# A change to a kernel

A Trainium2 kernel in Tile for eight cores. Each change is traced through the code before it is run; then its result is given, and at the end why.

## The inputs

From the reference program:

~~~python
kernel_name = 'mk_adaln_d1_jaxref_r4_a59ed6'
~~~

The reference program's inputs, by name, type and shape, before any split over the cores:

~~~text
L0_attn_x: bfloat16 [1, 2048, 1024]
L0_attn_A_log: bfloat16 [1024, 16]
L0_attn_D: bfloat16 [1024]
L0_attn_x_proj_w: bfloat16 [64, 1024]
L0_attn_dt_proj_w: bfloat16 [1024, 32]
L0_attn_dt_proj_b: bfloat16 [1024]
L0_ffn_gate_w: bfloat16 [2752, 1024]
L0_ffn_up_w: bfloat16 [2752, 1024]
L0_ffn_down_w: bfloat16 [1024, 2752]
L0_ffn_gate_a: bfloat16 [16, 1024]
L0_ffn_gate_b: bfloat16 [2752, 16]
L0_ffn_up_a: bfloat16 [16, 1024]
L0_ffn_up_b: bfloat16 [2752, 16]
L0_ffn_down_a: bfloat16 [16, 2752]
L0_ffn_down_b: bfloat16 [1024, 16]
L0_c: bfloat16 [1, 1024]
L0_wmod: bfloat16 [1024, 6144]
~~~

## The kernel

This version passes the check below.

~~~python
import concourse.bass as bass
import concourse.tile as tile
from concourse import mybir
from concourse.masks import make_identity
BF = mybir.dt.bfloat16
F32 = mybir.dt.float32
ALU = mybir.AluOpType
ACT = mybir.ActivationFunctionType
AX = mybir.AxisListType
GROUPS = [list(range(8))]
MESH = ("core_a", "core_b", "hbm")
D = 1024
NT = 2048
NS = 16
HO = 344
HS = [128, 128, 88]
EPS = 1e-5
CHUNKS = [512, 512, 512, 256, 256]
DVE_HC = (6, 7, 14, 15)
def input_shard_spec():
    return {
        "L0_attn_A_log": (MESH, None),
        "L0_attn_D": (MESH,),
        "L0_attn_dt_proj_w": (MESH, None),
        "L0_attn_dt_proj_b": (MESH,),
        "L0_ffn_gate_w": (MESH, None),
        "L0_ffn_up_w": (MESH, None),
        "L0_ffn_gate_b": (MESH, None),
        "L0_ffn_up_b": (MESH, None),
        "L0_ffn_down_w": (None, MESH),
        "L0_ffn_down_a": (None, MESH),
    }
def kernel(tc, ins, outs):
    nc = tc.nc
    pid = nc.partition_id()
    x = ins["L0_attn_x"]
    wmod = ins["L0_wmod"]
    out = outs[0]
    cst = tc.tile_pool(name="cst", bufs=1)
    scn = tc.tile_pool(name="scn", bufs=2)
    psp = tc.tile_pool(name="psp", bufs=1, space=bass.MemoryType.PSUM)
    with cst as cst, scn as scn, psp as psp:
        ident = cst.tile([128, 128], BF, name="ident")
        onec = cst.tile([128, 1], BF, name="onec")
        mhalf = cst.tile([128, 1], F32, name="mhalf")
        hn = cst.tile([128, NS, 512], BF, name="hn")
        hTo = cst.tile([128, NT], BF, name="hTo")
        xcol = cst.tile([128, 16, 128], BF, name="xcol")
        dt = cst.tile([128, NT], F32, name="dt")
        Aneg = cst.tile([128, NS], F32, name="Aneg")
        dtb = cst.tile([128, 1], F32, name="dtb")
        gao = cst.tile([128, 1], F32, name="gao")
        sbo = cst.tile([128, 1], F32, name="sbo")
        cbo = cst.tile([128, 1], F32, name="cbo")
        BT = cst.tile([128, 16, NS], BF, name="BT")
        dgD = cst.tile([128, 128], BF, name="dgD")
        Er = cst.tile([128, D], BF, name="Er")
        gT = cst.tile([128, 8, HO], BF, name="gT")
        uT = cst.tile([128, 8, HO], BF, name="uT")
        dT = cst.tile([128, 3, D], BF, name="dT")
        bc_dram = nc.dram_tensor("bc_dram", [16, 8, 256], BF)
        pro_cm = tc.tile_pool(name="pro", bufs=1)
        pro = pro_cm.__enter__()
        cT = pro.tile([128, 8], BF, name="cT")
        nc.sync.dma_start(out=cT[:], in_=ins["L0_c"][0, :].rearrange("(p k) -> p k", p=128))
        xn = pro.tile([128, 2, D], BF, name="xn")
        for a in range(2):
            nc.sync.dma_start(out=xn[:, a, :], in_=x[0, bass.ds(pid * 256 + 128 * a, 128), :])
        wm = pro.tile([128, 8, 256], BF, name="wm")
        nc.scalar.dma_start(out=wm[:], in_=wmod[:, bass.ds(pid * 256, 256)].rearrange("(p k) c -> p k c", p=128))
        wx = pro.tile([64, D], BF, name="wx")
        nc.sync.dma_start(out=wx[:], in_=ins["L0_attn_x_proj_w"][:, :])
        wg = pro.tile([128, 4, 8, 128], BF, name="wg")
        for j in range(1):
            nc.scalar.dma_start(out=wg[:, j], in_=wmod[:, bass.ds(pid * 128 + 2048 + 1024 * j, 128)].rearrange("(p k) c -> p k c", p=128))
        al = pro.tile([128, NS], BF, name="al")
        dd = pro.tile([128, 1], BF, name="dd")
        dw = pro.tile([128, 32], BF, name="dw")
        db_ = pro.tile([128, 1], BF, name="db_")
        nc.gpsimd.dma_start(out=dw[:], in_=ins["L0_attn_dt_proj_w"][:, :])
        nc.gpsimd.dma_start(out=db_[:], in_=ins["L0_attn_dt_proj_b"][:].rearrange("(p o) -> p o", o=1))
        nc.gpsimd.dma_start(out=al[:], in_=ins["L0_attn_A_log"][:, :])
        nc.gpsimd.dma_start(out=dd[:], in_=ins["L0_attn_D"][:].rearrange("(p o) -> p o", o=1))
        make_identity(nc, ident[:])
        nc.vector.memset(onec[:], 1.0 / 1024)
        nc.vector.memset(mhalf[:], -0.5)
        th = pro.tile([128, 8], F32, name="th")
        sc = pro.tile([128, 8], BF, name="sc")
        nc.scalar.activation(th[:], cT[:], ACT.Tanh, scale=0.5)
        nc.vector.tensor_scalar(th[:], th[:], 0.5, 0.5, ALU.mult, ALU.add)
        nc.vector.tensor_tensor(sc[:], th[:], cT[:], ALU.mult)
        mp = psp.tile([128, 2], F32, name="mp", tag="sm")
        for j in range(2):
            for k in range(8):
                nc.tensor.matmul(mp[:, j:j + 1], wm[:, k, 128 * j:128 * j + 128], sc[:, k:k + 1], start=(k == 0), stop=(k == 7))
        ms = pro.tile([128, 2], F32, name="ms")
        nc.vector.tensor_copy(ms[:], mp[:])
        mg = pro.tile([128, 8, 2], F32, name="mg")
        with tc.collective(replica_groups=GROUPS, shared_outs=[mg[:]], sems=1) as cc:
            inc = cc.remote_dma_broadcast_einops(mg[:], ms[:], remote_sem=cc.sems[0], repeat="R p f -> S p R f")
            cc.wait_inc(cc.sems[0], inc, acquire=[mg[:]])
        xh = pro.tile([128, 2, D], BF, name="xh")
        xhT = pro.tile([128, 8, 256], BF, name="xhT")
        for a in range(2):
            st = pro.tile([128, 2, 6], F32, name="st", tag="st", bufs=2)
            mv = pro.tile([128, 2], F32, name="mv", tag="mv", bufs=2)
            rs = pro.tile([128, 1], F32, name="rs", tag="rs", bufs=2)
            for q in range(2):
                nc.vector.bn_stats(st[:, q, :], xn[:, a, 512 * q:512 * q + 512])
            nc.vector.bn_aggr(mv[:], st[:])
            nc.vector.tensor_scalar(rs[:], mv[:, 1:2], EPS, None, ALU.add)
            nc.gpsimd.tensor_tensor(rs[:], rs[:], mhalf[:], ALU.pow)
            nc.vector.tensor_scalar(xh[:, a, :], xn[:, a, :], mv[:, 0:1], rs[:], ALU.subtract, ALU.mult)
        for k2 in range(4):
            hp = psp.tile([128, 2, 2, 128], BF, name="hp", tag="gu", bufs=3)
            for k in range(2):
                for a in range(2):
                    nc.tensor.transpose(hp[:, k, a, :], xh[:, a, 256 * k2 + 128 * k:256 * k2 + 128 * k + 128], ident[:])
            dst = xhT[:, 2 * k2:2 * k2 + 2, :]
            src = hp[:].rearrange("p k a t -> p k (a t)")
            if k2 % 2 == 0:
                nc.vector.tensor_copy(dst, src)
            else:
                nc.scalar.copy(dst, src)
        xhTo = pro.tile([128, 8, 256], BF, name="xhTo")
        with tc.collective(replica_groups=GROUPS, shared_outs=[xhTo[:]], sems=1, stream="a") as cc:
            inc = cc.remote_dma_broadcast_einops(xhTo[:], xhT[:], remote_sem=cc.sems[0], rearrange="R p S f -> S p R f")
            cc.wait_inc(cc.sems[0], inc, acquire=[xhTo[:]])
        wxT = pro.tile([128, 8, 64], BF, name="wxT")
        wxp = psp.tile([128, 8, 64], BF, name="wxp", tag="gu", bufs=3)
        for k in range(8):
            nc.tensor.transpose(wxp[:, k, :], wx[:, 128 * k:128 * k + 128], ident[0:64, 0:64])
        nc.scalar.copy(wxT[:], wxp[:])
        dwp = psp.tile([32, 128], BF, name="dwp", tag="gu", bufs=3)
        nc.tensor.transpose(dwp[:], dw[:], ident[:])
        dwT = pro.tile([32, 128], BF, name="dwT")
        nc.scalar.copy(dwT[:], dwp[:])
        nc.scalar.activation(Aneg[:], al[:], ACT.Exp)
        nc.gpsimd.tensor_scalar(Aneg[:], Aneg[:], -1.0, None, ALU.mult)
        nc.gpsimd.tensor_copy(dtb[:], db_[:])
        mall = mg[:].rearrange("p r j -> p (r j)")
        ca1 = pro.tile([128, 8], F32, name="ca1")
        sab = pro.tile([128, 8], BF, name="sab")
        nc.vector.tensor_scalar(ca1[:], mall[:, 8:16], 1.0, None, ALU.add)
        nc.vector.tensor_copy(sab[:], mall[:, 0:8])
        wxs = pro.tile([128, 8, 64], BF, name="wxs")
        nc.vector.tensor_tensor(wxs[:], wxT[:], ca1[:].rearrange("p k -> p k ()").to_broadcast([128, 8, 64]), ALU.mult)
        xb = psp.tile([64, 1], F32, name="xb", tag="sm")
        for k in range(8):
            nc.tensor.matmul(xb[:], wxT[:, k, :], sab[:, k:k + 1], start=(k == 0), stop=(k == 7))
        xbs = pro.tile([64, 1], F32, name="xbs")
        nc.vector.tensor_copy(xbs[:], xb[:])
        xpp = psp.tile([64, 256], F32, name="xpp", tag="gu", bufs=3)
        for k in range(8):
            nc.tensor.matmul(xpp[:], wxs[:, k, :], xhT[:, k, :], start=(k == 0), stop=(k == 7))
        xps = pro.tile([64, 256], BF, name="xps")
        nc.scalar.activation(xps[:], xpp[:], ACT.Identity, bias=xbs[:])
        xpd = pro.tile([48, 8, 256], BF, name="xpd")
        with tc.collective(replica_groups=GROUPS, shared_outs=[xpd[:], bc_dram[:]], sems=2, stream="b") as cc:
            inc = cc.remote_dma_broadcast_einops(xpd[:], xps[0:48, :], remote_sem=cc.sems[0], repeat="R p f -> S p R f")
            inc2 = cc.remote_dma_broadcast_einops(bc_dram[:], xps[48:64, :], remote_sem=cc.sems[1], repeat="R p f -> S p R f")
            cc.wait_inc(cc.sems[0], inc, acquire=[xpd[:]])
            cc.wait_inc(cc.sems[1], inc2, acquire=[bc_dram[:]])
        def clamp(dst, src, n, half):
            sg = pro.tile([128, 8], F32, name="sg", tag="sg", bufs=2)
            nc.vector.tensor_scalar(sg[:, :n], src, 0.0, None, ALU.is_ge)
            nc.vector.tensor_scalar(sg[:, :n], sg[:, :n], 2.0 * half, -1.0 * half, ALU.mult, ALU.add)
            ng = pro.tile([128, 8], F32, name="ng", tag="ng", bufs=2)
            nc.vector.tensor_scalar(ng[:, :n], src, -1.0, 0.25, ALU.mult, ALU.max)
            nc.vector.tensor_tensor(dst, src, ng[:, :n], ALU.max)
            nc.vector.tensor_tensor(dst, dst, sg[:, :n], ALU.mult)
        gp_ = psp.tile([128, 1], F32, name="gap", tag="sm")
        for k in range(8):
            nc.tensor.matmul(gp_[:], wg[:, 0, k, :], sc[:, k:k + 1], start=(k == 0), stop=(k == 7))
        gas = pro.tile([128, 1], F32, name="gas")
        nc.vector.tensor_copy(gas[:], gp_[:])
        clamp(gao[:], gas[:], 1, 1.0)
        gaD = pro.tile([128, 1], F32, name="gaD")
        nc.vector.tensor_tensor(gaD[:], gao[:], dd[:], ALU.mult)
        nc.vector.tensor_scalar(dgD[:], ident[:], gaD[:], None, ALU.mult)
        sao = pro.tile([128, 2], F32, name="sao")
        nc.vector.tensor_copy(sao[:, 0:1], mall[:, bass.ds(pid, 1)])
        nc.vector.tensor_scalar(sao[:, 1:2], mall[:, bass.ds(pid + 8, 1)], 1.0, None, ALU.add)
        xf = xhTo[:].rearrange("p r t -> p (r t)")
        for q in range(4):
            nc.vector.tensor_scalar(hTo[:, 512 * q:512 * q + 512], xf[:, 512 * q:512 * q + 512], sao[:, 1:2], sao[:, 0:1], ALU.mult, ALU.add)
        xd = xpd[:].rearrange("p r t -> p (r t)")
        for q in range(2):
            btp = psp.tile([128, 8, NS], BF, name="btp", tag="sm")
            for b in range(8):
                t_ = (8 * q + b) * 128
                nc.tensor.transpose(btp[:, b, :], xd[32:48, t_:t_ + 128], ident[32:48, 32:48])
            nc.vector.tensor_copy(BT[:, 8 * q:8 * q + 8, :], btp[:])
        for q in range(4):
            dp = psp.tile([128, 512], F32, name="dp", tag="gu", bufs=3)
            nc.tensor.matmul(dp[:], dwT[:], xd[0:32, 512 * q:512 * q + 512], start=True, stop=True)
            nc.scalar.activation(dt[:, 512 * q:512 * q + 512], dp[:], ACT.Softplus, bias=dtb[:])
        bcv = bc_dram[:].rearrange("k r t -> k (r t)")
        NCH = len(CHUNKS)
        T0 = [sum(CHUNKS[:c]) for c in range(NCH)]
        events = []
        state = {"ffn": None}
        def at(t, fn):
            events.append((t, len(events), fn))
        def run_until(t):
            while events:
                events.sort(key=lambda e: (e[0], e[1]))
                if events[0][0] > t:
                    return
                events.pop(0)[2]()
        us, uts, dgs, cts, ans, hcs, zs = {}, {}, {}, {}, {}, {}, {}
        def load_c(c, q):
            t0, T = T0[c], CHUNKS[c]
            ct = scn.tile([128, 4, 512], BF, name="Ct", tag="Ct", bufs=4)
            nc.sync.dma_start(out=ct[:, :, :T], in_=bcv[4 * q:4 * q + 4, t0:t0 + T].rearrange("n t -> () n t").to_broadcast([128, 4, T]))
            cts[c, q] = ct
        def make_u(c):
            t0, T = T0[c], CHUNKS[c]
            u = scn.tile([128, 512], BF, name="u", tag="u")
            nc.vector.scalar_tensor_tensor(u[:, :T], dt[:, t0:t0 + T], gao[:], hTo[:, t0:t0 + T], ALU.mult, ALU.mult)
            us[c] = u
        def make_ut(c):
            nb = CHUNKS[c] // 128
            utp = psp.tile([128, 4, 128], BF, name="utp", tag="sm")
            for b in range(nb):
                nc.tensor.transpose(utp[:, b, :], us[c][:, 128 * b:128 * b + 128], ident[:])
            ut = scn.tile([128, 4, 128], BF, name="ut", tag="ut")
            nc.scalar.copy(ut[:, :nb], utp[:, :nb])
            uts[c] = ut
        def make_dg(c, b):
            db = scn.tile([128, NS, 128], BF, name="db", tag="db", bufs=8)
            nc.gpsimd.affine_select(out=db[:], in_=BT[:, T0[c] // 128 + b, :].rearrange("p n -> p n ()").to_broadcast([128, NS, 128]), pattern=[[0, NS], [-1, 128]], base=0, channel_multiplier=1, compare_op=ALU.is_equal, fill=0.0)
            dgs[c, b] = db
        def exp_(c, n):
            t0, T = T0[c], CHUNKS[c]
            an = scn.tile([128, 512], F32, name="an", tag="an", bufs=5)
            nc.scalar.activation(an[:, :T], dt[:, t0:t0 + T], ACT.Exp, scale=Aneg[:, n:n + 1])
            ans[c, n] = an
        bps = {}
        def mul_b(c, n):
            nb = CHUNKS[c] // 128
            bp = psp.tile([128, 512], F32, name="bp", tag="b", bufs=3)
            for b in range(nb):
                nc.tensor.matmul(bp[:, 128 * b:128 * b + 128], uts[c][:, b, :], dgs[c, b][:, n, :], start=True, stop=True, skip_group_check=True)
            bps[c, n] = bp
        def scan_(c, n):
            T = CHUNKS[c]
            init = hn[:, n, CHUNKS[c - 1] - 1:CHUNKS[c - 1]] if c else 0.0
            nc.vector.tensor_tensor_scan(hn[:, n, :T], ans[c, n][:, :T], bps[c, n][:, :T], init, ALU.mult, ALU.add)
        def mul_c(c, n):
            T = CHUNKS[c]
            ct = cts[c, n // 4]
            if n in DVE_HC:
                if n % 2:
                    hc = scn.tile([128, 2, 512], BF, name="hcv", tag="hcv", bufs=2)
                    nc.vector.tensor_tensor(hc[:, :, :T], hn[:, n - 1:n + 1, :T], ct[:, n % 4 - 1:n % 4 + 1, :T], ALU.mult)
                    hcs[c, n - 1], hcs[c, n] = hc[:, 0, :T], hc[:, 1, :T]
            else:
                hc = scn.tile([128, 512], BF, name="hc", tag="hc", bufs=6)
                nc.gpsimd.tensor_tensor(hc[:, :T], hn[:, n, :T], ct[:, n % 4, :T], ALU.mult)
                hcs[c, n] = hc[:, :T]
        def sum_z(c, n):
            t0, T = T0[c], CHUNKS[c]
            nb = T // 128
            if n == 0:
                zs[c] = psp.tile([128, 512], F32, name="z", tag="z", bufs=1)
            z = zs[c]
            nc.tensor.matmul(z[:, :T], ident[:], hcs[c, n], start=(n == 0), stop=False, skip_group_check=True)
            if n == NS - 1:
                nc.tensor.matmul(z[:, :T], dgD[:], hTo[:, t0:t0 + T], start=False, stop=False, skip_group_check=True)
                for b in range(nb):
                    nc.tensor.matmul(z[:, 128 * b:128 * b + 128], xcol[:, t0 // 128 + b, :], ident[:], start=False, stop=(b == nb - 1), skip_group_check=True)
        def plan_ffn(c, now):
            ffn = state["ffn"]
            T = CHUNKS[c]
            t0 = T0[c]
            nb = T // 128
            f = T / 512
            z = zs[c]
            v = {}
            def stats():
                x1 = ffn.tile([128, 512], BF, name="x1", tag="x1", bufs=3)
                sq = ffn.tile([128, 512], BF, name="sq", tag="sq", bufs=1)
                nc.scalar.copy(x1[:, :T], z[:, :T])
                nc.scalar.activation(sq[:, :T], z[:, :T], ACT.Square)
                sp = psp.tile([128, 4, 2], F32, name="sp", tag="sm")
                for b in range(nb):
                    nc.tensor.matmul(sp[:, b, 0:1], x1[:, 128 * b:128 * b + 128], onec[:], start=True, stop=True, skip_group_check=True)
                    nc.tensor.matmul(sp[:, b, 1:2], sq[:, 128 * b:128 * b + 128], onec[:], start=True, stop=True, skip_group_check=True)
                v["x1"], v["sp"] = x1, sp
            def stats2():
                ss = ffn.tile([128, 4, 2], F32, name="ss", tag="ss", bufs=2)
                nc.vector.tensor_copy(ss[:, :nb], v["sp"][:, :nb])
                sg = ffn.tile([128, 64], F32, name="sg", tag="sg", bufs=2)
                sg = sg[:, :16 * nb].rearrange("p (r b f) -> p r b f", r=8, b=nb)
                with tc.collective(replica_groups=GROUPS, shared_outs=[sg], sems=1, stream="s") as cc:
                    inc = cc.remote_dma_broadcast_einops(sg, ss[:, :nb], remote_sem=cc.sems[0], repeat="R p b f -> S p R b f")
                    cc.wait_inc(cc.sems[0], inc, acquire=[sg])
                v["sg"] = sg
            def norm1():
                sr = ffn.tile([128, 4, 2], F32, name="sr", tag="sr", bufs=1)
                nc.vector.tensor_reduce(sr[:, :nb], v["sg"].rearrange("p r b f -> p b f r"), AX.X, ALU.add)
                m2 = ffn.tile([128, 4], F32, name="m2", tag="m2", bufs=1)
                nc.vector.tensor_tensor(m2[:, :nb], sr[:, :nb, 0], sr[:, :nb, 0], ALU.mult)
                rn = ffn.tile([128, 4], F32, name="rn", tag="rn", bufs=1)
                nc.vector.scalar_tensor_tensor(m2[:, :nb], sr[:, :nb, 1], EPS, m2[:, :nb], ALU.add, ALU.subtract)
                nc.gpsimd.tensor_tensor(rn[:, :nb], m2[:, :nb], mhalf[:].to_broadcast([128, nb]), ALU.pow)
                v["sr"], v["rn"] = sr, rn
            def norm2():
                sr, rn = v["sr"], v["rn"]
                rnb = ffn.tile([128, 2, 4], BF, name="rnb", tag="rnb", bufs=1)
                nc.vector.tensor_copy(rnb[:, 0, :nb], rn[:, :nb])
                nc.vector.scalar_tensor_tensor(rnb[:, 1, :nb], sr[:, :nb, 0], -1.0, rn[:, :nb], ALU.mult, ALU.mult)
                rb = psp.tile([128, 512], F32, name="rb", tag="gu", bufs=3)
                nb_ = psp.tile([128, 512], F32, name="nb", tag="gu", bufs=3)
                for j, ps in enumerate((rb, nb_)):
                    for b in range(nb):
                        nc.tensor.matmul(ps[:, 128 * b:128 * b + 128], rnb[:, j, b:b + 1].to_broadcast([128, 128]), ident[:], start=True, stop=True, skip_group_check=True)
                v["rb"], v["nb"] = rb, nb_
            def norm3():
                h2 = ffn.tile([128, 512], BF, name="h2", tag="h2", bufs=2)
                t1 = ffn.tile([128, 512], F32, name="t1", tag="t1", bufs=1)
                nc.vector.tensor_tensor(t1[:, :T], v["x1"][:, :T], v["rb"][:, :T], ALU.mult)
                nc.vector.tensor_tensor(t1[:, :T], t1[:, :T], v["nb"][:, :T], ALU.add)
                nc.scalar.activation(h2[:, :T], t1[:, :T], ACT.Identity, bias=sbo[:], scale=cbo[:])
                v["h2"] = h2
            def gather():
                ha = ffn.tile([128, 8 * 512], BF, name="ha", tag="ha", bufs=2)
                ha = ha[:, :8 * T].rearrange("p (r t) -> p r t", r=8)
                with tc.collective(replica_groups=GROUPS, shared_outs=[ha], sems=1, stream="h") as cc:
                    inc = cc.remote_dma_broadcast_einops(ha, v["h2"][:, :T], remote_sem=cc.sems[0], repeat="R p f -> S p R f")
                    cc.wait_inc(cc.sems[0], inc, acquire=[ha])
                v["ha"] = ha
                v["hid"] = ffn.tile([128, 3, 512], BF, name="hid", tag="hid", bufs=2)
            def mm(k3, W, key):
                m, c0 = HS[k3], 128 * k3
                ps = psp.tile([128, 512], F32, name="g" + key, tag="gu", bufs=3)
                for k in range(8):
                    nc.tensor.matmul(ps[:m, :T], W[:, k, c0:c0 + m], v["ha"][:, k, :], start=(k == 0), stop=(k == 7))
                v[key, k3] = ps
            def act_g(k3):
                m = HS[k3]
                tn = ffn.tile([128, 512], BF, name="tn", tag="tn", bufs=2)
                nc.scalar.activation(tn[:m, :T], v["g", k3][:m, :T], ACT.Tanh, scale=0.5)
                nc.vector.scalar_tensor_tensor(tn[:m, :T], tn[:m, :T], 1.0, v["g", k3][:m, :T], ALU.add, ALU.mult)
                v["t", k3] = tn
            def act_u(k3):
                m = HS[k3]
                uu = ffn.tile([128, 512], BF, name="uu", tag="uu", bufs=2)
                nc.scalar.copy(uu[:m, :T], v["u", k3][:m, :T])
                nc.vector.tensor_tensor(v["hid"][:m, k3, :T], v["t", k3][:m, :T], uu[:m, :T], ALU.mult)
            def down(b, hh):
                if b == 0 and hh == 0:
                    v["pt"] = ffn.tile([128, 4, D], BF, name="pt", tag="pt", bufs=2)
                dp = psp.tile([128, 512], F32, name="dpp", tag="gu", bufs=3)
                nc.tensor.matmul(dp[:], v["x1"][:, 128 * b:128 * b + 128], Er[:, 512 * hh:512 * hh + 512], start=True, stop=False)
                for k3 in range(3):
                    m = HS[k3]
                    nc.tensor.matmul(dp[:], v["hid"][:m, k3, 128 * b:128 * b + 128], dT[:m, k3, 512 * hh:512 * hh + 512], start=False, stop=(k3 == 2))
                v["d", b, hh] = dp
            def evac(b, hh):
                nc.scalar.copy(v["pt"][:, b, 512 * hh:512 * hh + 512], v["d", b, hh][:])
            def scatter():
                pt = v["pt"][:, :nb]
                ro = ffn.tile([16, 4, D], BF, name="ro", tag="ro", bufs=1)
                ro = ro[:, :nb]
                with tc.collective(replica_groups=GROUPS, shared_outs=[ro], shared_ins=[pt], sems=1, stream="r") as cc:
                    inc = cc.remote_dma_broadcast_einops(ro, pt, remote_sem=cc.sems[0], reduce="R (S i) b f -> S i b f", op=ALU.add)
                    cc.wait_inc(cc.sems[0], inc, acquire=[ro], acquire_for_writing=[pt])
                v["ro"] = ro
            def spread():
                og = ffn.tile([128, 4, D], BF, name="og", tag="og", bufs=1)
                og = og[:, :nb]
                with tc.collective(replica_groups=GROUPS, shared_outs=[og], sems=1, stream="o") as cc:
                    inc = cc.remote_dma_broadcast_einops(og, v["ro"], remote_sem=cc.sems[0], repeat="R i b f -> S (R i) b f")
                    cc.wait_inc(cc.sems[0], inc, acquire=[og])
                v["og"] = og
            def store():
                nc.sync.dma_start(out=out[0, t0:t0 + T, :].rearrange("(b p) d -> p b d", p=128), in_=v["og"])
            stats()
            at(now + 1.6, stats2)
            at(now + 5.0, norm1)
            at(now + 6.2, norm2)
            at(now + 7.2, norm3)
            at(now + 9.0, gather)
            t = max(now + 11.5 + 2.9 * f, state.get("pe", 0.0))
            q = 2.5 * f
            for k3 in range(3):
                at(t, lambda k3=k3: mm(k3, gT, "g"))
                at(t + q, lambda k3=k3: act_g(k3))
                at(t + q, lambda k3=k3: mm(k3, uT, "u"))
                at(t + 2 * q, lambda k3=k3: act_u(k3))
                t += 2 * q
            t += 1.2
            for b in range(nb):
                for hh in range(2):
                    at(t, lambda b=b, hh=hh: down(b, hh))
                    at(t + 1.3, lambda b=b, hh=hh: evac(b, hh))
                    t += 1.25
            state["pe"] = t
            t = max(t + 2.0, state.get("ro", 0.0))
            at(t, scatter)
            t += 2.5 + 5.8 * f
            t = max(t, state.get("og", 0.0))
            at(t, spread)
            state["ro"] = t + 0.1
            t += 2.0 + 2.9 * f
            at(t, store)
            state["og"] = t + 0.1
        p = {}
        def late_loads():
            p["raw"] = []
            p["la"] = []
            gub = p["gub"] = pro.tile([128, 2, 3, 16], BF, name="gub")
            for j, nm in enumerate(("gate", "up")):
                t = pro.tile([128, 3, D], BF, name="raw_" + nm)
                src = ins[f"L0_ffn_{nm}_w"]
                nc.sync.dma_start(out=t[:, 0:2], in_=src[0:256, :].rearrange("(k p) d -> p k d", p=128))
                nc.sync.dma_start(out=t[0:88, 2, :], in_=src[256:344, :])
                p["raw"].append(t)
                src = ins[f"L0_ffn_{nm}_b"]
                la = pro.tile([16, D], BF, name=f"la{j}")
                nc.sync.dma_start(out=gub[:, j, 0:2, :], in_=src[0:256, :].rearrange("(k p) r -> p k r", p=128))
                nc.sync.dma_start(out=gub[0:88, j, 2, :], in_=src[256:344, :])
                nc.sync.dma_start(out=la[:], in_=ins[f"L0_ffn_{nm}_a"][:, :])
                p["la"].append(la)
            for j in range(1, 4):
                nc.sync.dma_start(out=wg[:, j], in_=wmod[:, bass.ds(pid * 128 + 2048 + 1024 * j, 128)].rearrange("(p k) c -> p k c", p=128))
            rawd = p["rawd"] = pro.tile([128, 8, HO], BF, name="rawd")
            nc.sync.dma_start(out=rawd[:], in_=ins["L0_ffn_down_w"][:, :].rearrange("(k p) h -> p k h", p=128))
            lda = p["lda"] = pro.tile([16, HO], BF, name="lda")
            nc.sync.dma_start(out=lda[:], in_=ins["L0_ffn_down_a"][:, :])
            ldb = p["ldb"] = pro.tile([128, 8, 16], BF, name="ldb")
            nc.sync.dma_start(out=ldb[:], in_=ins["L0_ffn_down_b"][:, :].rearrange("(k p) r -> p k r", p=128))
            nc.sync.dma_start(out=xcol[:], in_=x[0, :, bass.ds(pid * 128, 128)].rearrange("(b p) d -> p b d", p=128))
        def lora_t():
            gbT = p["gbT"] = pro.tile([16, 2, HO], BF, name="gbT")
            bp = psp.tile([16, 2, 3, 128], BF, name="bpp", tag="sm")
            for j in range(2):
                for k in range(3):
                    m = HS[k]
                    nc.tensor.transpose(bp[:, j, k, :m], p["gub"][:m, j, k, :], ident[:m, :m])
            for j in range(2):
                nc.scalar.copy(gbT[:, j, :], bp[:, j].rearrange("p k t -> p (k t)")[:, :HO])
        def w_in(j, k):
            wp = psp.tile([128, 512], F32, name="wp", tag="gu", bufs=3)
            nc.tensor.matmul(wp[:, :HO], p["la"][j][:, 128 * k:128 * k + 128], p["gbT"][:, j, :], start=True, stop=False, skip_group_check=True)
            for h in range(3):
                m = HS[h]
                nc.tensor.matmul(wp[:, 128 * h:128 * h + m], p["raw"][j][:m, h, 128 * k:128 * k + 128], ident[:m, :m], start=False, stop=(h == 2), skip_group_check=True)
            p["w", j, k] = wp
        def w_in2(j, k):
            nc.scalar.copy((gT, uT)[j][:, k, :], p["w", j, k][:, :HO])
        def late_mod():
            lp = psp.tile([128, 3], F32, name="lp", tag="sm")
            for j in range(3):
                for k in range(8):
                    nc.tensor.matmul(lp[:, j:j + 1], wg[:, j + 1, k, :], sc[:, k:k + 1], start=(k == 0), stop=(k == 7))
            p["lp"] = lp
        def late_mod2():
            lms = pro.tile([128, 3], F32, name="lms")
            nc.vector.tensor_copy(lms[:], p["lp"][:])
            nc.vector.tensor_copy(sbo[:], lms[:, 0:1])
            nc.vector.tensor_scalar(cbo[:], lms[:, 1:2], 1.0, None, ALU.add)
            gbo = pro.tile([128, 1], F32, name="gbo")
            clamp(gbo[:], lms[:, 2:3], 1, 0.5)
            gba = p["gba"] = pro.tile([128, 8, 1], F32, name="gba")
            with tc.collective(replica_groups=GROUPS, shared_outs=[gba[:]], sems=1, stream="c") as cc:
                inc = cc.remote_dma_broadcast_einops(gba[:], gbo[:], remote_sem=cc.sems[0], repeat="R p f -> S p R f")
                cc.wait_inc(cc.sems[0], inc, acquire=[gba[:]])
        def late_mod3():
            dgb = p["dgb"] = pro.tile([128, 8, 128], BF, name="dgb")
            for k in range(8):
                nc.vector.tensor_scalar(dgb[:, k, :], ident[:], p["gba"][:, k, :], None, ALU.mult)
            dbT = p["dbT"] = pro.tile([16, 8, 128], BF, name="dbT")
            for q in range(2):
                dbp = psp.tile([16, 4, 128], F32, name="dbp", tag="gu", bufs=3)
                for k in range(4):
                    nc.tensor.matmul(dbp[:, k, :], p["ldb"][:, 4 * q + k, :], dgb[:, 4 * q + k, :], start=True, stop=True, skip_group_check=True)
                nc.scalar.copy(dbT[:, 4 * q:4 * q + 4, :], dbp[:])
        def w_out(h, q):
            m = HS[h]
            wp = psp.tile([128, 512], F32, name="wp2", tag="gu", bufs=3)
            nc.tensor.matmul(wp[:m, :], p["lda"][:, 128 * h:128 * h + m], p["dbT"][:, 4 * q:4 * q + 4, :].rearrange("p k t -> p (k t)"), start=True, stop=False, skip_group_check=True)
            for k in range(4):
                nc.tensor.matmul(wp[:m, 128 * k:128 * k + 128], p["rawd"][:, 4 * q + k, 128 * h:128 * h + m], p["dgb"][:, 4 * q + k, :], start=False, stop=(k == 3), skip_group_check=True)
            p["wd", h, q] = wp
        def w_out2(h, q):
            m = HS[h]
            nc.scalar.copy(dT[:m, h, 512 * q:512 * q + 512], p["wd", h, q][:m, :])
        def plan_prep():
            late_loads()
            at(12.0, lora_t)
            t = 12.6
            for j in range(2):
                for k in range(8):
                    at(t, lambda j=j, k=k: w_in(j, k))
                    at(t + 1.2, lambda j=j, k=k: w_in2(j, k))
                    t += 0.75
            at(18.0, late_mod)
            at(19.0, late_mod2)
            at(24.0, late_mod3)
            t = 25.5
            for h in range(3):
                for q in range(2):
                    at(t, lambda h=h, q=q: w_out(h, q))
                    at(t + 1.2, lambda h=h, q=q: w_out2(h, q))
                    t += 0.8
        with tc.manual_schedule():
            nc.gpsimd.memset(Er[:], 0.0)
            nc.gpsimd.tensor_copy(Er[:, bass.ds(pid * 128, 128)], ident[:])
            make_u(0)
            make_ut(0)
            for b in range(CHUNKS[0] // 128):
                make_dg(0, b)
            for q in range(4):
                load_c(0, q)
            plan_prep()
            steps = [(c, n) for c in range(NCH) for n in range(NS)]
            for g in range(3):
                exp_(*steps[g])
            mul_b(*steps[0])
            mul_b(*steps[1])
            LAG = 3
            now = 0.0
            zdone = 0
            def flush_z(upto):
                nonlocal zdone
                while zdone < upto:
                    c, n = steps[zdone]
                    sum_z(c, n)
                    zdone += 1
                    if n == NS - 1:
                        if state["ffn"] is None:
                            run_until(31.0)
                            pro_cm.__exit__(None, None, None)
                            ffn_cm = tc.tile_pool(name="ffn", bufs=1, reuse_waits="tile")
                            state["cm"], state["ffn"] = ffn_cm, ffn_cm.__enter__()
                        plan_ffn(c, now)
            for g, (c, n) in enumerate(steps):
                d = 1.6 * CHUNKS[c] / 512
                run_until(now)
                if c + 1 < NCH:
                    nbn = CHUNKS[c + 1] // 128
                    if n == 4:
                        make_u(c + 1)
                    if n == 6:
                        make_ut(c + 1)
                    if n in (3, 6, 9, 12) and (n - 3) // 3 < nbn:
                        make_dg(c + 1, (n - 3) // 3)
                    if n % 4 == 2:
                        load_c(c + 1, n // 4)
                if g + 3 < len(steps):
                    exp_(*steps[g + 3])
                tail = n in (0, 1) and c > 0
                flush_z(g + 1 - LAG if n >= LAG or c == 0 else (16 * c if n >= 1 else 16 * c - 2))
                scan_(c, n)
                if g + 2 < len(steps):
                    mul_b(*steps[g + 2])
                mul_c(c, n)
                now += d
            flush_z(len(steps))
            run_until(1e9)
            state["cm"].__exit__(None, None, None)
~~~

## The check

Each version is built for the chip and then run in the instruction-level simulator with its race detector on. The run must end, and the outputs must be finite and agree with the reference within bounds. A version can fail by a data race, a semaphore race, a deadlock, NaN or inf, wrong values, a read of memory that it has not written, or a refusal by the build. The simulator fills memory that was never written with NaN and refuses most reads of bytes that still belong to an earlier tile. Tile gives a tile its slot at its first write; tiles of one tag take their slots in the order in which the code first writes them, while other ready work may be reordered; a deadlock over slots is found when the kernel is built.

## Change 1, to the kernel above

~~~diff
--- before.py
+++ after.py
@@ -19,6 +19,7 @@
 DVE_HC = (6, 7, 14, 15)
 def input_shard_spec():
     return {
+        "L0_attn_x": (None, MESH, None),
         "L0_attn_A_log": (MESH, None),
         "L0_attn_D": (MESH,),
         "L0_attn_dt_proj_w": (MESH, None),
@@ -45,7 +46,7 @@
         mhalf = cst.tile([128, 1], F32, name="mhalf")
         hn = cst.tile([128, NS, 512], BF, name="hn")
         hTo = cst.tile([128, NT], BF, name="hTo")
-        xcol = cst.tile([128, 16, 128], BF, name="xcol")
+        xTo = cst.tile([128, 8, 256], BF, name="xTo")
         dt = cst.tile([128, NT], F32, name="dt")
         Aneg = cst.tile([128, NS], F32, name="Aneg")
         dtb = cst.tile([128, 1], F32, name="dtb")
@@ -54,33 +55,40 @@
         cbo = cst.tile([128, 1], F32, name="cbo")
         BT = cst.tile([128, 16, NS], BF, name="BT")
         dgD = cst.tile([128, 128], BF, name="dgD")
-        Er = cst.tile([128, D], BF, name="Er")
         gT = cst.tile([128, 8, HO], BF, name="gT")
         uT = cst.tile([128, 8, HO], BF, name="uT")
         dT = cst.tile([128, 3, D], BF, name="dT")
         bc_dram = nc.dram_tensor("bc_dram", [16, 8, 256], BF)
         pro_cm = tc.tile_pool(name="pro", bufs=1)
         pro = pro_cm.__enter__()
-        cT = pro.tile([128, 8], BF, name="cT")
-        nc.sync.dma_start(out=cT[:], in_=ins["L0_c"][0, :].rearrange("(p k) -> p k", p=128))
         xn = pro.tile([128, 2, D], BF, name="xn")
         for a in range(2):
-            nc.sync.dma_start(out=xn[:, a, :], in_=x[0, bass.ds(pid * 256 + 128 * a, 128), :])
+            nc.sync.dma_start(out=xn[:, a, :], in_=x[0, 128 * a:128 * a + 128, :])
+        cT = pro.tile([128, 8], BF, name="cT")
+        nc.scalar.dma_start(out=cT[:], in_=ins["L0_c"][0, :].rearrange("(p k) -> p k", p=128))
         wm = pro.tile([128, 8, 256], BF, name="wm")
         nc.scalar.dma_start(out=wm[:], in_=wmod[:, bass.ds(pid * 256, 256)].rearrange("(p k) c -> p k c", p=128))
         wx = pro.tile([64, D], BF, name="wx")
         nc.sync.dma_start(out=wx[:], in_=ins["L0_attn_x_proj_w"][:, :])
-        wg = pro.tile([128, 4, 8, 128], BF, name="wg")
-        for j in range(1):
-            nc.scalar.dma_start(out=wg[:, j], in_=wmod[:, bass.ds(pid * 128 + 2048 + 1024 * j, 128)].rearrange("(p k) c -> p k c", p=128))
         al = pro.tile([128, NS], BF, name="al")
         dd = pro.tile([128, 1], BF, name="dd")
         dw = pro.tile([128, 32], BF, name="dw")
         db_ = pro.tile([128, 1], BF, name="db_")
-        nc.gpsimd.dma_start(out=dw[:], in_=ins["L0_attn_dt_proj_w"][:, :])
-        nc.gpsimd.dma_start(out=db_[:], in_=ins["L0_attn_dt_proj_b"][:].rearrange("(p o) -> p o", o=1))
-        nc.gpsimd.dma_start(out=al[:], in_=ins["L0_attn_A_log"][:, :])
-        nc.gpsimd.dma_start(out=dd[:], in_=ins["L0_attn_D"][:].rearrange("(p o) -> p o", o=1))
+        nc.sync.dma_start(out=dw[:], in_=ins["L0_attn_dt_proj_w"][:, :])
+        nc.sync.dma_start(out=db_[:], in_=ins["L0_attn_dt_proj_b"][:].rearrange("(p o) -> p o", o=1))
+        nc.sync.dma_start(out=al[:], in_=ins["L0_attn_A_log"][:, :])
+        nc.sync.dma_start(out=dd[:], in_=ins["L0_attn_D"][:].rearrange("(p o) -> p o", o=1))
+        wg = pro.tile([128, 4, 8, 128], BF, name="wg")
+        nc.sync.dma_start(out=wg[:, 0], in_=wmod[:, bass.ds(pid * 128 + 2048, 128)].rearrange("(p k) c -> p k c", p=128))
+        p = {"raw": [], "la": []}
+        p["gub"] = pro.tile([128, 2, 3, 16], BF, name="gub")
+        for j, nm in enumerate(("gate", "up")):
+            src = ins[f"L0_ffn_{nm}_b"]
+            la = pro.tile([16, D], BF, name=f"la{j}")
+            nc.sync.dma_start(out=p["gub"][:, j, 0:2, :], in_=src[0:256, :].rearrange("(k p) r -> p k r", p=128))
+            nc.sync.dma_start(out=p["gub"][0:88, j, 2, :], in_=src[256:344, :])
+            nc.sync.dma_start(out=la[:], in_=ins[f"L0_ffn_{nm}_a"][:, :])
+            p["la"].append(la)
         make_identity(nc, ident[:])
         nc.vector.memset(onec[:], 1.0 / 1024)
         nc.vector.memset(mhalf[:], -0.5)
@@ -95,6 +103,14 @@
                 nc.tensor.matmul(mp[:, j:j + 1], wm[:, k, 128 * j:128 * j + 128], sc[:, k:k + 1], start=(k == 0), stop=(k == 7))
         ms = pro.tile([128, 2], F32, name="ms")
         nc.vector.tensor_copy(ms[:], mp[:])
+        for j, nm in enumerate(("gate", "up")):
+            t = pro.tile([128, 3, D], BF, name="raw_" + nm)
+            nc.gpsimd.tensor_copy(t[0:1, 0, 0:1], ms[0:1, 0:1])
+            nc.gpsimd.tensor_copy(t[0:1, 2, 0:1], ms[0:1, 0:1])
+            src = ins[f"L0_ffn_{nm}_w"]
+            nc.sync.dma_start(out=t[:, 0:2], in_=src[0:256, :].rearrange("(k p) d -> p k d", p=128))
+            nc.sync.dma_start(out=t[0:88, 2, :], in_=src[256:344, :])
+            p["raw"].append(t)
         mg = pro.tile([128, 8, 2], F32, name="mg")
         with tc.collective(replica_groups=GROUPS, shared_outs=[mg[:]], sems=1) as cc:
             inc = cc.remote_dma_broadcast_einops(mg[:], ms[:], remote_sem=cc.sems[0], repeat="R p f -> S p R f")
@@ -155,6 +171,8 @@
             nc.tensor.matmul(xpp[:], wxs[:, k, :], xhT[:, k, :], start=(k == 0), stop=(k == 7))
         xps = pro.tile([64, 256], BF, name="xps")
         nc.scalar.activation(xps[:], xpp[:], ACT.Identity, bias=xbs[:])
+        spw = pro.tile([128, 1], F32, name="spw")
+        nc.scalar.activation(spw[0:64, :], xps[:, 0:1], ACT.Softplus)
         xpd = pro.tile([48, 8, 256], BF, name="xpd")
         with tc.collective(replica_groups=GROUPS, shared_outs=[xpd[:], bc_dram[:]], sems=2, stream="b") as cc:
             inc = cc.remote_dma_broadcast_einops(xpd[:], xps[0:48, :], remote_sem=cc.sems[0], repeat="R p f -> S p R f")
@@ -191,10 +209,44 @@
                 t_ = (8 * q + b) * 128
                 nc.tensor.transpose(btp[:, b, :], xd[32:48, t_:t_ + 128], ident[32:48, 32:48])
             nc.vector.tensor_copy(BT[:, 8 * q:8 * q + 8, :], btp[:])
-        for q in range(4):
+        def softplus(q):
             dp = psp.tile([128, 512], F32, name="dp", tag="gu", bufs=3)
             nc.tensor.matmul(dp[:], dwT[:], xd[0:32, 512 * q:512 * q + 512], start=True, stop=True)
             nc.scalar.activation(dt[:, 512 * q:512 * q + 512], dp[:], ACT.Softplus, bias=dtb[:])
+        softplus(0)
+        xTp = pro.tile([128, 8, 256], BF, name="xTp")
+        for k2 in range(4):
+            hp = psp.tile([128, 2, 2, 128], BF, name="hp2", tag="gu", bufs=3)
+            for k in range(2):
+                for a in range(2):
+                    nc.tensor.transpose(hp[:, k, a, :], xn[:, a, 256 * k2 + 128 * k:256 * k2 + 128 * k + 128], ident[:])
+            nc.vector.tensor_copy(xTp[:, 2 * k2:2 * k2 + 2, :], hp[:].rearrange("p k a t -> p k (a t)"))
+        with tc.collective(replica_groups=GROUPS, shared_outs=[xTo[:]], sems=1, stream="a") as cc:
+            inc = cc.remote_dma_broadcast_einops(xTo[:], xTp[:], remote_sem=cc.sems[0], rearrange="R p S f -> S p R f")
+            cc.wait_inc(cc.sems[0], inc, acquire=[xTo[:]])
+        def lora_t():
+            gbT = p["gbT"] = pro.tile([16, 2, HO], BF, name="gbT")
+            bp = psp.tile([16, 2, 3, 128], BF, name="bpp", tag="sm")
+            for j in range(2):
+                for k in range(3):
+                    m = HS[k]
+                    nc.tensor.transpose(bp[:, j, k, :m], p["gub"][:m, j, k, :], ident[:m, :m])
+            for j in range(2):
+                nc.scalar.copy(gbT[:, j, :], bp[:, j].rearrange("p k t -> p (k t)")[:, :HO])
+        def w_in(j, k):
+            wp = psp.tile([128, 512], F32, name="wp", tag="gu", bufs=3)
+            nc.tensor.matmul(wp[:, :HO], p["la"][j][:, 128 * k:128 * k + 128], p["gbT"][:, j, :], start=True, stop=False, skip_group_check=True)
+            for h in range(3):
+                m = HS[h]
+                nc.tensor.matmul(wp[:, 128 * h:128 * h + m], p["raw"][j][:m, h, 128 * k:128 * k + 128], ident[:m, :m], start=False, stop=(h == 2), skip_group_check=True)
+            p["w", j, k] = wp
+        def w_in2(j, k):
+            (nc.vector.tensor_copy if k % 2 else nc.scalar.copy)((gT, uT)[j][:, k, :], p["w", j, k][:, :HO])
+        lora_t()
+        for j in range(2):
+            for k in range(8):
+                w_in(j, k)
+                w_in2(j, k)
         bcv = bc_dram[:].rearrange("k r t -> k (r t)")
         NCH = len(CHUNKS)
         T0 = [sum(CHUNKS[:c]) for c in range(NCH)]
@@ -228,6 +280,13 @@
             nc.scalar.copy(ut[:, :nb], utp[:, :nb])
             uts[c] = ut
         def make_dg(c, b):
+            if b == "all":
+                for b in range(CHUNKS[c] // 128):
+                    dgs[c, b] = scn.tile([128, NS, 128], BF, name="db", tag="db", bufs=8)
+                for q in range(4):
+                    for b in range(CHUNKS[c] // 128):
+                        nc.gpsimd.affine_select(out=dgs[c, b][:, 4 * q:4 * q + 4, :], in_=BT[:, T0[c] // 128 + b, 4 * q:4 * q + 4].rearrange("p n -> p n ()").to_broadcast([128, 4, 128]), pattern=[[0, 4], [-1, 128]], base=0, channel_multiplier=1, compare_op=ALU.is_equal, fill=0.0)
+                return
             db = scn.tile([128, NS, 128], BF, name="db", tag="db", bufs=8)
             nc.gpsimd.affine_select(out=db[:], in_=BT[:, T0[c] // 128 + b, :].rearrange("p n -> p n ()").to_broadcast([128, NS, 128]), pattern=[[0, NS], [-1, 128]], base=0, channel_multiplier=1, compare_op=ALU.is_equal, fill=0.0)
             dgs[c, b] = db
@@ -268,8 +327,7 @@
             nc.tensor.matmul(z[:, :T], ident[:], hcs[c, n], start=(n == 0), stop=False, skip_group_check=True)
             if n == NS - 1:
                 nc.tensor.matmul(z[:, :T], dgD[:], hTo[:, t0:t0 + T], start=False, stop=False, skip_group_check=True)
-                for b in range(nb):
-                    nc.tensor.matmul(z[:, 128 * b:128 * b + 128], xcol[:, t0 // 128 + b, :], ident[:], start=False, stop=(b == nb - 1), skip_group_check=True)
+                nc.tensor.matmul(z[:, :T], ident[:], xTo[:].rearrange("p r t -> p (r t)")[:, t0:t0 + T], start=False, stop=True, skip_group_check=True)
         def plan_ffn(c, now):
             ffn = state["ffn"]
             T = CHUNKS[c]
@@ -353,13 +411,18 @@
                 if b == 0 and hh == 0:
                     v["pt"] = ffn.tile([128, 4, D], BF, name="pt", tag="pt", bufs=2)
                 dp = psp.tile([128, 512], F32, name="dpp", tag="gu", bufs=3)
-                nc.tensor.matmul(dp[:], v["x1"][:, 128 * b:128 * b + 128], Er[:, 512 * hh:512 * hh + 512], start=True, stop=False)
                 for k3 in range(3):
                     m = HS[k3]
-                    nc.tensor.matmul(dp[:], v["hid"][:m, k3, 128 * b:128 * b + 128], dT[:m, k3, 512 * hh:512 * hh + 512], start=False, stop=(k3 == 2))
+                    nc.tensor.matmul(dp[:], v["hid"][:m, k3, 128 * b:128 * b + 128], dT[:m, k3, 512 * hh:512 * hh + 512], start=(k3 == 0), stop=(k3 == 2))
                 v["d", b, hh] = dp
             def evac(b, hh):
                 nc.scalar.copy(v["pt"][:, b, 512 * hh:512 * hh + 512], v["d", b, hh][:])
+            def resid():
+                xp_ = psp.tile([128, 4, 128], BF, name="xr", tag="gu", bufs=3)
+                for b in range(nb):
+                    nc.tensor.transpose(xp_[:, b, :], v["x1"][:, 128 * b:128 * b + 128], ident[:])
+                own = v["pt"][:, :nb, bass.ds(pid * 128, 128)]
+                nc.vector.tensor_tensor(own, own, xp_[:, :nb], ALU.add)
             def scatter():
                 pt = v["pt"][:, :nb]
                 ro = ffn.tile([16, 4, D], BF, name="ro", tag="ro", bufs=1)
@@ -384,7 +447,7 @@
             at(now + 7.2, norm3)
             at(now + 9.0, gather)
             t = max(now + 11.5 + 2.9 * f, state.get("pe", 0.0))
-            q = 2.5 * f
+            q = 2.9 * f
             for k3 in range(3):
                 at(t, lambda k3=k3: mm(k3, gT, "g"))
                 at(t + q, lambda k3=k3: act_g(k3))
@@ -395,9 +458,10 @@
             for b in range(nb):
                 for hh in range(2):
                     at(t, lambda b=b, hh=hh: down(b, hh))
-                    at(t + 1.3, lambda b=b, hh=hh: evac(b, hh))
-                    t += 1.25
+                    at(t + 1.2, lambda b=b, hh=hh: evac(b, hh))
+                    t += 1.1
             state["pe"] = t
+            at(t + 0.5, resid)
             t = max(t + 2.0, state.get("ro", 0.0))
             at(t, scatter)
             t += 2.5 + 5.8 * f
@@ -407,23 +471,7 @@
             t += 2.0 + 2.9 * f
             at(t, store)
             state["og"] = t + 0.1
-        p = {}
         def late_loads():
-            p["raw"] = []
-            p["la"] = []
-            gub = p["gub"] = pro.tile([128, 2, 3, 16], BF, name="gub")
-            for j, nm in enumerate(("gate", "up")):
-                t = pro.tile([128, 3, D], BF, name="raw_" + nm)
-                src = ins[f"L0_ffn_{nm}_w"]
-                nc.sync.dma_start(out=t[:, 0:2], in_=src[0:256, :].rearrange("(k p) d -> p k d", p=128))
-                nc.sync.dma_start(out=t[0:88, 2, :], in_=src[256:344, :])
-                p["raw"].append(t)
-                src = ins[f"L0_ffn_{nm}_b"]
-                la = pro.tile([16, D], BF, name=f"la{j}")
-                nc.sync.dma_start(out=gub[:, j, 0:2, :], in_=src[0:256, :].rearrange("(k p) r -> p k r", p=128))
-                nc.sync.dma_start(out=gub[0:88, j, 2, :], in_=src[256:344, :])
-                nc.sync.dma_start(out=la[:], in_=ins[f"L0_ffn_{nm}_a"][:, :])
-                p["la"].append(la)
             for j in range(1, 4):
                 nc.sync.dma_start(out=wg[:, j], in_=wmod[:, bass.ds(pid * 128 + 2048 + 1024 * j, 128)].rearrange("(p k) c -> p k c", p=128))
             rawd = p["rawd"] = pro.tile([128, 8, HO], BF, name="rawd")
@@ -432,25 +480,6 @@
             nc.sync.dma_start(out=lda[:], in_=ins["L0_ffn_down_a"][:, :])
             ldb = p["ldb"] = pro.tile([128, 8, 16], BF, name="ldb")
             nc.sync.dma_start(out=ldb[:], in_=ins["L0_ffn_down_b"][:, :].rearrange("(k p) r -> p k r", p=128))
-            nc.sync.dma_start(out=xcol[:], in_=x[0, :, bass.ds(pid * 128, 128)].rearrange("(b p) d -> p b d", p=128))
-        def lora_t():
-            gbT = p["gbT"] = pro.tile([16, 2, HO], BF, name="gbT")
-            bp = psp.tile([16, 2, 3, 128], BF, name="bpp", tag="sm")
-            for j in range(2):
-                for k in range(3):
-                    m = HS[k]
-                    nc.tensor.transpose(bp[:, j, k, :m], p["gub"][:m, j, k, :], ident[:m, :m])
-            for j in range(2):
-                nc.scalar.copy(gbT[:, j, :], bp[:, j].rearrange("p k t -> p (k t)")[:, :HO])
-        def w_in(j, k):
-            wp = psp.tile([128, 512], F32, name="wp", tag="gu", bufs=3)
-            nc.tensor.matmul(wp[:, :HO], p["la"][j][:, 128 * k:128 * k + 128], p["gbT"][:, j, :], start=True, stop=False, skip_group_check=True)
-            for h in range(3):
-                m = HS[h]
-                nc.tensor.matmul(wp[:, 128 * h:128 * h + m], p["raw"][j][:m, h, 128 * k:128 * k + 128], ident[:m, :m], start=False, stop=(h == 2), skip_group_check=True)
-            p["w", j, k] = wp
-        def w_in2(j, k):
-            nc.scalar.copy((gT, uT)[j][:, k, :], p["w", j, k][:, :HO])
         def late_mod():
             lp = psp.tile([128, 3], F32, name="lp", tag="sm")
             for j in range(3):
@@ -490,29 +519,21 @@
             nc.scalar.copy(dT[:m, h, 512 * q:512 * q + 512], p["wd", h, q][:m, :])
         def plan_prep():
             late_loads()
-            at(12.0, lora_t)
-            t = 12.6
-            for j in range(2):
-                for k in range(8):
-                    at(t, lambda j=j, k=k: w_in(j, k))
-                    at(t + 1.2, lambda j=j, k=k: w_in2(j, k))
-                    t += 0.75
-            at(18.0, late_mod)
-            at(19.0, late_mod2)
-            at(24.0, late_mod3)
-            t = 25.5
+            for q in range(1, 4):
+                at(3.0, lambda q=q: softplus(q))
+            at(12.0, late_mod)
+            at(12.5, late_mod2)
+            at(16.5, late_mod3)
+            t = 17.5
             for h in range(3):
                 for q in range(2):
                     at(t, lambda h=h, q=q: w_out(h, q))
                     at(t + 1.2, lambda h=h, q=q: w_out2(h, q))
                     t += 0.8
         with tc.manual_schedule():
-            nc.gpsimd.memset(Er[:], 0.0)
-            nc.gpsimd.tensor_copy(Er[:, bass.ds(pid * 128, 128)], ident[:])
             make_u(0)
             make_ut(0)
-            for b in range(CHUNKS[0] // 128):
-                make_dg(0, b)
+            make_dg(0, "all")
             for q in range(4):
                 load_c(0, q)
             plan_prep()
@@ -532,13 +553,13 @@
                     zdone += 1
                     if n == NS - 1:
                         if state["ffn"] is None:
-                            run_until(31.0)
+                            run_until(23.0)
                             pro_cm.__exit__(None, None, None)
                             ffn_cm = tc.tile_pool(name="ffn", bufs=1, reuse_waits="tile")
                             state["cm"], state["ffn"] = ffn_cm, ffn_cm.__enter__()
                         plan_ffn(c, now)
             for g, (c, n) in enumerate(steps):
-                d = 1.6 * CHUNKS[c] / 512
+                d = (1.25 if c == 0 else 1.75) * CHUNKS[c] / 512
                 run_until(now)
                 if c + 1 < NCH:
                     nbn = CHUNKS[c + 1] // 128
~~~

### Trace

1. Hunks in order.
- x is sharded on its token axis; `xcol` becomes `xTo` [128,8,256]; `Er` goes.
- Small loads change queue; `gub`, `la` and `raw_*` load early, `raw_*` behind two Pool copies of `ms`.
- `spw` is a spare Softplus output. `softplus(q)` is split off, and q=1..3 go to time 3.0.
- `xTp` plus a second collective on stream "a" fill `xTo`. `lora_t`, `w_in` and `w_in2` (tags sm, gu) leave the timed plan.
- `make_dg(c, "all")` writes four `db` tiles in quarters. `sum_z` adds `xTo`.
- `down` loses the `Er` matmul; `resid` (tag gu) adds the transpose of x1 into `pt`.
- Times change: q=2.9f, down spacing 1.1, evac +1.2, prep earlier, `run_until(23.0)`, d=1.25 or 1.75.

2. x sharding. Each core holds 256 tokens, and `x[0, 128*a:128*a+128, :]` with a=0,1 covers rows 0..255. The old read was `pid*256+128a`, the same rows if the shard order follows pid, as `A_log` already does. `xcol`, the other reader of x, is gone. No out-of-range row remains.

3. Is `xTo` what `xcol` was? `hp2` slot (k,a) holds features 128k.. by tokens 128a.., so `xTp[:,k,:]` is feature block k over 256 tokens. `"R p S f -> S p R f"` sends block S to core S at position R. Flattened, `xTo` is 128 own features by 2048 tokens, and ident.T @ `xTo[t0:t0+T]` equals the old transposed `xcol` sum. The last matmul carries `stop=True` over all T columns; start stays at n=0. `wait_inc(... acquire=[xTo[:]])` precedes every reader in the code. Each hp2 tile is 1024 bytes with even runs, so the bf16 transposes fit one bank.

4. Early weights. Pool writes `t[0:1,0,0:1]` and `t[0:1,2,0:1]` from SBUF `ms`; the DMAs then overwrite them, a tracked write-after-write. Row 2 is loaded for 88 partitions, and `w_in` reads `[:m]` with m=88 at h=2. `gub` likewise. Columns 128+128+88=344 match `wp[:, :HO]`. `gT` and `uT` are written by k even on ACT and k odd on DVE, all 16 blocks. Each `wp` is read right after it is written, and its readers need nothing from a later gu tile, so three slots suffice.

5. Softplus. Does anything read `dt` beyond column 512 before time 3.0? now = 1.25g, so `run_until(3.75)` at g=3 issues q=1..3. `make_u(1)` is at g=4 and `exp_` for chunk 1 starts at g=13. The first exps read only 0..511, from `softplus(0)`. `xpd` and `dwT` are still alive.

6. `make_dg(0,"all")`: q=0..3, n=4q..4q+3, pattern `[[0,4],[-1,128]]`, value p-j, so the same diagonal. All 16 n are filled. Four tiles now and four for chunk 1 make the eight slots.

7. Pool exit. Last `w_out` is at 17.5+4.0=21.5 and its copy at 22.7, below 23.0. The exit runs at c=1, n=1, with now=21.75. No pro name is used after it. `xTp` adds 4096 bytes and `Er` gave back 2048. By tally cst is about 50 KiB, scn 72 KiB and pro about 70 KiB, under about 208 KiB.

8. gu slots in the manual part (3 banks). The suspicion: `norm2` holds rb and nb for 1.0 while downs hold up to two. ffn plans start at 21.75, 49.75, 76.875, 90.875 and 104.
- Chunk 0: mm from 36.15, downs at 54.75, 55.85, 56.95, evacs at 55.95, 57.05. Chunk 1 `norm2` falls at 55.95 and `norm3` at 56.95, both near ties. If `norm2` comes first, nb waits for evac0 on ACT, the next event, which needs only down0. Then down2 waits for evac1 or norm3, neither needing a later PE instruction. No step boundary lies in 56.95..57.05 (steps at 56.75, 58.5).
- Chunk 1: downs from 82.75; chunk 2 `norm2` at 83.075 gives three open. down1 at 83.85 is the fourth and needs evac0 at 83.95, but the step at 83.875 (c=3, n=9) is issued between.

9. What does that step put on ACT ahead of evac0? Only `exp_(3,12)`, needing the `an` slot freed by scan (3,7), whose `mul_b` was issued at n=5. `make_ut` (ACT behind PE) is n=6, and stats ran at n=1. So ACT reaches evac0, down1 runs, and `norm3` at 84.075 frees rb and nb. No cycle.

10. Remaining overlaps. Chunk 2 mm runs 91.55 to 108.95; chunk 3 `norm2` at 97.075 plus one open tile is three, and at 97.35 `act_u` closes before the next mm. Chunk 4 `norm2` at 110.2 follows down0 at 110.15; `norm3` at 111.2 precedes down1 at 111.25. `resid` at 92.05 meets one open g tile.

11. `resid`. The last evac is at t_end+0.1, `resid` at +0.5, `scatter` at +2.0 or later, so the code order gives evac, add, send. DVE takes one PSUM input (`xp_`) and one SBUF input, output in SBUF; the PSUM page of the Trainium skill allows one PSUM tensor input and any read dtype. The transposed x1 is [token, own feature], and columns `pid*128` are those `Er` selected; only the owner adds it, so the reduce counts it once. The cost is one more bf16 rounding. `start=(k3 == 0)` replaces the start of the removed matmul.

12. Reuse. x1 has 3 buffers: x1(3) at 90.875 takes x1(0), last read at 64.05; x1(4) at 104 takes x1(1), read until 92.05. ha(4) at 113 follows the last mm of chunk 2 at 106.05. sm: sp closes 1.6 after it opens, clear of `make_ut`; lp closes at 12.5.

13. `spw` reads written `xps` on 64 partitions and feeds nothing. Queue changes of loads move no bytes.

14. Weighing: no certain fault appears. The riskiest new access is down1 of chunk 1 as fourth gu tile, closed by `evac` needing only down0 while ACT ahead of it holds only `exp_`. Next is `resid` writing `pt` at a register offset, ordered by tracked accesses before `scatter`. A pass is the forecast, with slot order as the main doubt.

Verdict before the run: it passes the check (chance of passing: 80 in 100).

### Result

The version passed the check.

## Why change 1 passed

A near version deadlocked:

~~~text
concourse.bass_interp.DeadlockException: Deadlock detected!
Tile an_1911 (needed by I-1912, InstActivation from kernel.py::296) is waiting for a slot of tag 'an' (without tag= or offset=, a tile's tag is its name) of pool 'scn' (bufs=5); all of that tag's slots are held by an_1821, an_1835, an_1866, an_1887, an_1897.
Tile xr_1874 (needed by I-1875, InstMatmult from kernel.py::423) is waiting for a slot of tag 'sm' of pool 'psp' (bufs=1); all of that tag's slots are held by sp_1845.
If the tiles on a line above must be live at the same time, raise bufs= for their tag or give some of them another tag.
[cut]
~~~

From that version to this one:

~~~diff
--- before.py
+++ after.py
@@ -419,5 +419,5 @@
                 nc.scalar.copy(v["pt"][:, b, 512 * hh:512 * hh + 512], v["d", b, hh][:])
             def resid():
-                xp_ = psp.tile([128, 4, 128], BF, name="xr", tag="sm")
+                xp_ = psp.tile([128, 4, 128], BF, name="xr", tag="gu", bufs=3)
                 for b in range(nb):
                     nc.tensor.transpose(xp_[:, b, :], v["x1"][:, 128 * b:128 * b + 128], ident[:])
@@ -521,5 +521,5 @@
             late_loads()
             for q in range(1, 4):
-                at(7.0, lambda q=q: softplus(q))
+                at(3.0, lambda q=q: softplus(q))
             at(12.0, late_mod)
             at(12.5, late_mod2)
~~~

The place most easily broken is the PSUM slot of `resid`. Chunk 1's last slot in the plan ends at 82.75 + 8 × 1.1 = 91.55, so `resid` is due at 92.05. Chunk 3's `stats` runs at 90.875 and opens `sp` in tag `sm`, a single slot; `stats2` empties it only at 92.475. The step at 92.625 therefore issues `resid` first, then `stats2`.

In the near version `xr` had tag `sm`. Its transpose waited for `sp_1845`. The copy that frees `sp` stood on VectorE behind `resid`'s `tensor_tensor`, which needs that transpose: a cycle. The message names `xr_1874` and `sp_1845`. These belong to chunks 1 and 3, because no other `resid` call falls between a `stats` and its `stats2`. The `an` line fits: scans queue on VectorE behind the same add, so ScalarE gets no slot.

Here `tag="gu", bufs=3` breaks the cycle. At 92.05 only chunk 2's `g` tile from 91.55 is open, since the last `evac` came at 91.65. The other calls, at 64.05, 119.45, 133.75 and 148.05, also meet at most one open `gu` tile. The deciding rule, one slot held until its reader runs, comes from the message together with the code's order.

The second changed line has no part in this deadlock, since `softplus` opens only `gu` tiles. It mends another fault: at 7.0 the calls are issued at g=6, after `make_u(1)` at g=4 has read columns of `dt` that nothing had written.

The trace in hindsight. The forecast was right. Step 10 decided it: "`resid` at 92.05 meets one open g tile" holds on recount. Step 12 gave the other half, that `sp` stays open for 1.6, but never put `resid` at 92.05 inside `sp`'s span of 90.875 to 92.475. The reason the tag matters was therefore not stated, and step 14 put down1 of chunk 1 first.



The pass settles the open doubt over slot order: the near ties at 55.95 and at 83.85 to 84.075 build and run. It also supports the unprinted detail that tracked accesses order the register-offset write of `pt` before `scatter`. It settles nothing about the chip.

To carry over. When a new PSUM tile is added to a timed plan, place its moment inside the open span of every tile sharing its tag, and check whether the instruction that frees the slot is queued, on the same engine, behind one that needs the new tile.
